# A change to a kernel

A Trainium2 kernel in Tile. Each change is traced through the code before it is run; then its result is given, and at the end why.

## The inputs

From the reference program:

~~~python
kernel_name = 'mk_macaron_d4_jaxref_r8_8a83c4'
~~~

The reference program's inputs, by name, type and shape:

~~~text
L0_attn_x: float32 [8, 512, 128]
L0_attn_Wqkv: float32 [384, 128]
L0_attn_bqkv: float32 [384]
L0_attn_Wr: float32 [257, 8]
L0_attn_br: float32 [257]
L0_ffn_gate_w: float32 [8, 128]
L0_ffn_experts_gate_up: float32 [8, 352, 128]
L0_ffn_experts_down: float32 [8, 128, 176]
L0_ffn_shared_gate_w: float32 [352, 128]
L0_ffn_shared_up_w: float32 [352, 128]
L0_ffn_shared_down_w: float32 [128, 352]
L0_ffn_shared_expert_gate_w: float32 [1, 128]
L1_attn_Wq: float32 [128, 128]
L1_attn_Wk: float32 [128, 128]
L1_attn_Wv: float32 [128, 1024]
L1_attn_Wo: float32 [1024, 128]
L1_ffn_in_proj_w: float32 [384, 128]
L1_ffn_in_proj_b: float32 [384]
L1_ffn_out_w: float32 [128, 128]
L1_ffn_out_b: float32 [128]
L1_ffn_ln1_g: float32 [128]
L1_ffn_ln1_b: float32 [128]
L1_ffn_router_w: float32 [8, 128]
L1_ffn_router_b: float32 [8]
L1_ffn_w1: float32 [8, 128, 128]
L1_ffn_b1: float32 [8, 128]
L1_ffn_w2: float32 [8, 128, 128]
L1_ffn_b2: float32 [8, 128]
L1_ffn_ln2_g: float32 [128]
L1_ffn_ln2_b: float32 [128]
L2_attn_Wq: float32 [128, 128]
L2_attn_Wv: float32 [128, 128]
L2_attn_Wc: float32 [128, 128]
L2_attn_Wp1: float32 [128, 128]
L2_attn_Wp2: float32 [128, 128]
L2_attn_identity: float32 [128]
L2_ffn_router_w: float32 [8, 128]
L2_ffn_expert_fc: float32 [8, 128, 512]
L2_ffn_expert_proj: float32 [8, 128, 512]
L3_attn_Wq: float32 [16, 8, 128]
L3_attn_bq: float32 [16, 8]
L3_attn_Wk: float32 [16, 8, 128]
L3_attn_bk: float32 [16, 8]
L3_attn_Wv: float32 [16, 8, 128]
L3_attn_bv: float32 [16, 8]
L3_attn_Wo: float32 [128, 128]
L3_attn_bo: float32 [128]
L3_ffn_router_w: float32 [64, 128]
L3_ffn_w_gate: float32 [64, 128, 96]
L3_ffn_w_up: float32 [64, 128, 96]
L3_ffn_w_down: float32 [64, 96, 128]
L3_ffn_ws_gate_up: float32 [128, 192]
L3_ffn_ws_down: float32 [96, 128]
~~~

## The kernel

This version passes the check below. Parts that the changes do not touch are left out, as marked.

~~~python
import math
from contextlib import ExitStack, contextmanager
import numpy as np
import concourse.bass as bass
import concourse.tile as tile
from concourse import bass_utils, mybir
from concourse.masks import make_identity
from concourse._compat import with_exitstack
F32 = mybir.dt.float32
I32 = mybir.dt.int32
AF = mybir.ActivationFunctionType
ALU = mybir.AluOpType
AX = mybir.AxisListType
P = 128
D = 128
NB = 8
BT = 512
NT = 32
NTOK = NB * BT
NH = 16
HD = 8
NF0 = 14
# ... lines 23 to 28 stand in the diff
NREL = 257
SCALE = 1.0 / math.sqrt(HD)
C_REV, C_INC, C_KEY, C_IOTA, C_MASK, C_ONE8, C_ALL = 0, 8, 16, 48, 560, 688, 692
def interleave(main, side):
    n = len(main)
    done = 0
    for i, step in enumerate(main):
        step()
        want = (len(side) * (i + 1)) // n
        while done < want:
            side[done]()
            done += 1
def bc(ap, axis, n):
    u = ap.unsqueeze(axis)
    shape = list(u.shape)
    shape[axis] = n
    return u.to_broadcast(shape)
class Slot:
    def __init__(self, flat):
        self.flat = flat
        self.off = 0
    def view(self, shape):
        n = int(np.prod(shape[1:]))
        ap = self.flat[0 : shape[0], self.off : self.off + n]
        self.off += n
        if len(shape) == 3:
            ap = ap.rearrange("p (a b) -> p a b", b=shape[2])
        return ap
class Net:
    def __init__(self, ctx, tc, ins, out):
        self.tc, self.nc, self.ins, self.out = tc, tc.nc, ins, out
        nc = self.nc
        self.const = ctx.enter_context(tc.tile_pool(name="const", bufs=1))
        self.small = ctx.enter_context(tc.tile_pool(name="small", bufs=2))
        self.dram = ctx.enter_context(
            tc.tile_pool(name="dram", bufs=4, space=bass.MemoryType.DRAM)
        )
        const = self.const
        self.X = const.tile([P, NT, D], F32, name="X")
        for b in range(NB):
            nc.scalar.dma_start(
                out=self.X[:, 4 * b : 4 * b + 4, :],
                in_=ins["x"][b].rearrange("(j p) c -> p j c", p=P),
            )
        self.ident = const.tile([P, P], F32, name="ident")
        make_identity(nc, self.ident)
        self.cst = const.tile([P, C_ALL], F32, name="cst")
        nc.scalar.dma_start(out=self.cst, in_=ins["cst"])
        self.sel8 = const.tile([8, 8, P], F32, name="sel8")
        nc.scalar.dma_start(out=self.sel8, in_=ins["sel8"])
        self.mhalf = const.tile([P, 8], F32, name="mhalf")
        nc.gpsimd.memset(self.mhalf, -0.5)
        self.slots = {"a": const.tile([P, 9104], F32, name="slot_a")}
        self.w = {}
    def load(self, slot, names):
        s = Slot(self.slots[slot])
        for name in names:
            src = self.ins[name]
            v = s.view(src.shape)
            self.nc.sync.dma_start(out=v, in_=src)
            self.w[name] = v
        return s
    def big(self):
        return self.psum.tile([P, 2, BT], F32, name="ps_big", tag="big")
    def mid(self):
        return self.psum.tile([P, BT], F32, name="ps_mid", tag="mid")
    def acc(self):
        return self.psum.tile([P, BT], F32, name="ps_acc", tag="acc")
    @contextmanager
    def banks(self):
        with self.tc.tile_pool(name="psum", bufs=2, space=bass.MemoryType.PSUM) as p:
# ... lines 100 to 103 left out
    def turned(self):
        with self.tc.tile_pool(name="turned", bufs=1) as p:
            self.XT = p.tile([P, NB, BT], F32, name="XT")
            yield
        self.XT = None
    def sm(self, shape, tag):
        return self.small.tile(shape, F32, name=tag, tag=tag)
    def xblk(self, b):
        return self.X[:, 4 * b : 4 * b + 4, :]
    def normalize(self, src, dst, eps=EPS_LN):
        nc = self.nc
        n = len(src)
        mv = self.sm([P, n, 2], "ln_mv")
        for j in range(n):
            st = self.sm([P, 6], "ln_st")
            nc.vector.bn_stats(st, src[j])
            nc.vector.bn_aggr(mv[:, j, :], st)
        rs = self.sm([P, n], "ln_rs")
        nc.vector.tensor_scalar(rs, mv[:, :, 1], eps, None, ALU.add)
        nc.gpsimd.tensor_tensor(out=rs, in0=rs, in1=self.mhalf[:, 0:n], op=ALU.pow)
        for j in range(n):
            nc.vector.tensor_scalar(
                dst[:, j, :], src[j], mv[:, j, 0:1], rs[:, j : j + 1],
                ALU.subtract, ALU.mult,
            )
    def transpose4(self, src, dst, engine="act"):
        nc = self.nc
        ps = self.mid()
        for j in range(4):
            nc.tensor.transpose(ps[:, j * P : (j + 1) * P], src[:, j, :], self.ident)
        if engine == "act":
            nc.scalar.copy(dst, ps)
        else:
            nc.vector.tensor_copy(dst, ps)
    def ln_steps(self, pool, b):
        box = {}
        def s0():
            box["xn"] = pool.tile([P, 4, D], F32, name="xn", tag="xn", bufs=1)
            self.normalize([self.X[:, 4 * b + j, :] for j in range(4)], box["xn"])
        def s1():
            self.transpose4(box["xn"], self.XT[:, b, :])
        return [s0, s1]
    def add_from_features(self, pool, ps, b, coef):
        nc = self.nc
        o = pool.tile([P, BT], F32, name="oT", tag="oT")
        nc.scalar.copy(o, ps)
        pt = self.mid()
        for j in range(4):
            nc.tensor.transpose(
                pt[:, j * P : (j + 1) * P], o[:, j * P : (j + 1) * P], self.ident
            )
        x = self.xblk(b).rearrange("p j c -> p (j c)")
        nc.vector.scalar_tensor_tensor(x, pt, coef, x, ALU.mult, ALU.add)
    def softmax8(self, lg, n, extra=None):
        nc = self.nc
        nm = self.sm([P, n], "r_nm")
        nc.vector.tensor_reduce(nm, lg, AX.X, ALU.max, negate=True)
        d = self.sm([P, n, 9], "r_d")
        nc.vector.tensor_tensor(d[:, :, 0:8], lg, bc(nm, 2, 8), ALU.add)
        if extra is None:
            nc.scalar.activation(d[:, :, 0:8], d[:, :, 0:8], AF.Exp)
        else:
            nc.vector.tensor_scalar(d[:, :, 8:9], extra, -1.0, None, ALU.mult)
            nc.scalar.activation(d, d, AF.Exp)
        s = self.sm([P, n, 2], "r_s")
        nc.vector.tensor_reduce(s[:, :, 0:1], d[:, :, 0:8], AX.X, ALU.add)
        if extra is None:
            nc.vector.reciprocal(s[:, :, 0:1], s[:, :, 0:1])
        else:
            nc.vector.tensor_scalar(s[:, :, 1:2], d[:, :, 8:9], 1.0, None, ALU.add)
            nc.vector.reciprocal(s, s)
        p = self.sm([P, n, 8], "r_p")
        nc.vector.tensor_tensor(p, d[:, :, 0:8], s[:, :, 0:1].to_broadcast([P, n, 8]), ALU.mult)
        return p, s
    def first_max(self, p, n, tag):
        nc = self.nc
        m = self.sm([P, n], "r_m")
        nc.vector.tensor_reduce(m, p, AX.X, ALU.max)
        key = self.sm([P, n, 8], "r_key")
        nc.vector.tensor_tensor(key, p, bc(m, 2, 8), ALU.is_equal)
        nc.vector.tensor_tensor(key, key, bc(self.cst[:, C_REV : C_REV + 8], 1, n), ALU.mult)
        nc.vector.tensor_reduce(m, key, AX.X, ALU.max)
        sel = self.sm([P, n, 8], tag)
        nc.vector.tensor_tensor(sel, key, bc(m, 2, 8), ALU.is_equal)
        return sel
    def top2(self, p, n):
        nc = self.nc
        s1 = self.first_max(p, n, "r_s1")
        p2 = self.sm([P, n, 8], "r_p2")
        nc.vector.scalar_tensor_tensor(p2, s1, -2.0, p, ALU.mult, ALU.add)
        s2 = self.first_max(p2, n, "r_s2")
        nc.vector.tensor_tensor(s1, s1, s2, ALU.add)
        return s1
    def ffn0(self):
        nc, w = self.nc, self.w
        with self.tc.tile_pool(name="f0", bufs=2) as pool:
            wts = {}
            def prep(b):
                box = {}
                def logits():
                    ps = self.mid()
                    for j in range(4):
                        nc.tensor.matmul(
                            out=ps[:, j * 9 : j * 9 + 9],
                            lhsT=self.XT[:, b, j * P : (j + 1) * P],
                            rhs=w["f0_gate"], start=True, stop=True,
                        )
                    lg = self.sm([P, 4, 9], "r_lg")
# ... lines 212 to 216 left out
                def route():
                    p, s = box["p"], box["s"]
                    mask = self.top2(p, 4)
                    w9 = self.sm([P, 4, 9], "r_w9")
                    nc.vector.tensor_tensor(w9[:, :, 0:8], p, mask, ALU.mult)
                    nc.vector.tensor_copy(w9[:, :, 8:9], s[:, :, 1:2])
                    box["w9"] = w9
                def weights():
                    ps = self.mid()
                    for j in range(4):
                        nc.tensor.transpose(
                            ps[0:9, j * P : (j + 1) * P], box["w9"][:, j, :], self.ident
# ... lines 229 to 231 left out
                    wts[b] = wt
                return self.ln_steps(pool, b) + [logits, soft, route, weights]
            def main(b):
                box = {"h": {}}
                def up(c):
                    gu = self.big()
                    cs = slice(c * P, (c + 1) * P)
                    nc.tensor.matmul(out=gu[:, 0, :], lhsT=w["f0_g"][:, cs], rhs=self.XT[:, b, :], start=True, stop=True)
                    nc.tensor.matmul(out=gu[:, 1, :], lhsT=w["f0_u"][:, cs], rhs=self.XT[:, b, :], start=True, stop=True)
                    wb = self.mid()
                    nc.tensor.matmul(out=wb, lhsT=w["f0_sel"][:, cs], rhs=wts[b], start=True, stop=True)
                    sg = pool.tile([P, BT], F32, name="sg", tag="sg")
                    nc.scalar.activation(sg, gu[:, 0, :], AF.Silu)
                    nc.vector.tensor_tensor(sg, sg, gu[:, 1, :], ALU.mult)
                    h = pool.tile([P, BT], F32, name="h", tag="h")
                    nc.vector.tensor_tensor(h, sg, wb, ALU.mult)
                    box["h"][c] = h
                def down(c):
                    if c == 0:
                        box["acc"] = self.acc()
                    nc.tensor.matmul(
                        out=box["acc"], lhsT=w["f0_d"][:, c, :], rhs=box["h"].pop(c),
                        start=(c == 0), stop=(c == NF0 - 1),
                    )
                def step(c):
# ... lines 257 to 260 left out
                    if c == NF0:
                        self.add_from_features(pool, box["acc"], b, 0.5)
# ... lines 263 to 265 left out
            for b in range(NB):
                interleave(main(b), prep(b + 1) if b + 1 < NB else [])
    def attention0(self):
        nc, w = self.nc, self.w
        with ExitStack() as ctx:
            pool = ctx.enter_context(self.tc.tile_pool(name="at0", bufs=2))
            psum = ctx.enter_context(self.tc.tile_pool(name="ps0", bufs=2, space=bass.MemoryType.PSUM))
            NU = NB * 4
# ... lines 274 to 282 left out
            nc.vector.tensor_scalar(kb[:, 0, :], w["a0_bk"], SCALE, None, ALU.mult)
            nc.vector.tensor_scalar(kb[:, 1, :], kb[:, 0, :], rdiff[:, 0:1], None, ALU.add)
# ... lines 285 to 292 left out
            zero = pool.tile([P, 8, 129], F32, name="zero", bufs=1)
            nc.gpsimd.memset(zero, 0.0)
            rows_ = []
            for n in range(4):
                d = self.dram.tile([2, 4, P, BT], F32, name="rel_rows%d" % n, tag="rel_rows%d" % n, bufs=1)
                nc.sync.dma_start(out=d[:, :, :, 383:512].rearrange("k i p u -> p (k i) u"), in_=zero)
                rows_.append(d)
            Q, K, KF, E, S, PT, ACC, XN, XT = {}, {}, {}, {}, {}, {}, {}, {}, {}
            def norm(b):
                XN[b] = pool.tile([P, 4, D], F32, name="xn", tag="xn", bufs=1)
                self.normalize([self.X[:, 4 * b + j, :] for j in range(4)], XN[b])
            def turn_x(b):
# ... lines 305 to 308 left out
                XT[b] = pool.tile([P, BT], F32, name="XT", tag="XT")
# ... lines 310 to 327 left out
            def keys(u):
                b, t = divmod(u, 4)
                ps = one()
                nc.tensor.matmul(out=ps, lhsT=w["a0_k"][:, t, :], rhs=XT[b], start=True, stop=True)
                kt = pool.tile([P, BT], F32, name="KT", tag="KT")
                nc.scalar.activation(kt, ps, AF.Identity, bias=kb[:, 0, t : t + 1], scale=SCALE)
                kf = pool.tile([P, 256], F32, name="KF", tag="KF")
                nc.scalar.activation(kf, ps[:, 0:256], AF.Identity, bias=kb[:, 1, t : t + 1], scale=SCALE)
                K[u], KF[u] = kt, kf
# ... lines 337 to 365 left out
            def fetch(m):
                d, pb = rows_[m % 4], pbs[m % 3]
                for k in range(2):
                    o = d.offset + k * 4 * P * BT
                    ends = bass.AP(d.tensor, o + 255, [[BT - 1, P], [3 * P * BT - P, 2], [1, 256]])
                    nc.sync.dma_start(
                        out=pb[:, k, 0:1024].rearrange("p (e c) -> p e c", e=2)[:, :, 0:256], in_=ends
                    )
                    inner = bass.AP(d.tensor, o + P * BT + 127, [[BT - 1, P], [P * BT, 2], [1, 384]])
                    pi = pb[:, k, 768 : 768 + 896]
                    nc.sync.dma_start(
                        out=bass.AP(pi.tensor, pi.offset, [list(pi.ap[0]), [512, 2], [1, 384]]), in_=inner
                    )
            def scores(n):
                m, i = divmod(n, 4)
                u, hp = divmod(m, 2)
                qt, kt, kf = Q[u], K[u], KF[u]
# ... lines 383 to 409 left out
            def turn(n):
# ... lines 411 to 414 left out
                for k in range(2):
# ... lines 416 to 418 left out
                    dst, src = PT[m][:, k, :, i * P : (i + 1) * P], ps.rearrange("p (j i) -> p j i", j=4)
# ... lines 420 to 458 left out
            def at(n, f):
# ... lines 460 to 481 left out
    def attention1(self):
        nc, w = self.nc, self.w
        with ExitStack() as ctx:
            pool = ctx.enter_context(self.tc.tile_pool(name="at1", bufs=2))
            psum = ctx.enter_context(self.tc.tile_pool(name="ps1", bufs=2, space=bass.MemoryType.PSUM))
# ... lines 487 to 490 left out
            def mid():
                return psum.tile([P, BT], F32, name="ps_mid", tag="mid", bufs=2)
# ... lines 493 to 505 left out
            Q, K, Q2, PT, ACC, OT, V, SUMS, XN, XT = {}, {}, {}, {}, {}, {}, {}, {}, {}, {}
            def norm(b):
                XN[b] = pool.tile([P, 4, D], F32, name="xn", tag="xn", bufs=1)
                self.normalize([self.X[:, 4 * b + j, :] for j in range(4)], XN[b])
            def turn_x(b):
# ... lines 511 to 514 left out
                XT[b] = pool.tile([P, BT], F32, name="XT", tag="XT", bufs=1)
# ... lines 516 to 533 left out
            def keys(u):
                b, t = divmod(u, 4)
                ps = mid()
                nc.tensor.matmul(out=ps, lhsT=w["a1_k"][:, t, :], rhs=XT[b], start=True, stop=True)
                kt = pool.tile([P, BT], F32, name="KT", tag="KT", bufs=3)
                nc.scalar.activation(kt, ps, AF.Identity, bias=self.cst[:, C_ONE8 : C_ONE8 + 1], scale=1.0)
                K[u] = kt
# ... lines 541 to 640 left out
            def at(n, f):
# ... lines 642 to 668 left out
    def attention3(self):
        nc, w = self.nc, self.w
        with ExitStack() as ctx:
            pool = ctx.enter_context(self.tc.tile_pool(name="at3", bufs=2))
            psum = ctx.enter_context(self.tc.tile_pool(name="ps3", bufs=1, space=bass.MemoryType.PSUM))
# ... lines 674 to 676 left out
            def big():
                return psum.tile([P, 2, BT], F32, name="ps_big", tag="big", bufs=3)
            def mid():
                return psum.tile([P, BT], F32, name="ps_mid", tag="mid", bufs=1)
            def acc():
                return psum.tile([P, BT], F32, name="ps_acc", tag="acc", bufs=1)
# ... lines 683 to 708 left out
            def keys(u):
                b, t = divmod(u, 4)
                ps = mid()
                nc.tensor.matmul(out=ps, lhsT=w["a3_k"][:, t, :], rhs=self.XT[:, b, :], start=True, stop=True)
                kt = pool.tile([P, BT], F32, name="KT", tag="KT", bufs=3)
                nc.scalar.activation(kt, ps, AF.Identity, bias=w["a3_bk"][:, t : t + 1], scale=1.0)
                K[u] = kt
# ... lines 716 to 814 left out
            def at(n, f):
# ... lines 816 to 839 left out
    def ffn1(self):
        nc, w = self.nc, self.w
        scale = 1.0 / math.sqrt(HD)
        with self.tc.tile_pool(name="f1", bufs=1) as pool, self.tc.tile_pool(name="f1b", bufs=2) as pool2:
# ... lines 844 to 847 left out
            def prep(bt):
# ... lines 849 to 879 left out
                def soft():
# ... lines 881 to 885 left out
                    flat = sc.rearrange("p t s h -> p (t s h)")
# ... lines 887 to 910 left out
                def project(hf):
# ... lines 912 to 914 left out
                    hs = slice(4 * hf, 4 * hf + 4)
# ... lines 916 to 930 left out
                def turned(hf):
                    hs = slice(4 * hf, 4 * hf + 4)
                    self.transpose4(box["h"][:, hs, :], box["ht"][:, hs, :].rearrange("p t b -> p (t b)"))
                steps += [lambda: project(0), lambda: project(1), lambda: turned(0), lambda: turned(1)]
                def router():
# ... lines 936 to 941 left out
                    nc.vector.tensor_tensor(
                        lg, ps[:, 0:64].rearrange("p (t e) -> p t e", e=8), bc(w["f1_rb"], 1, 8), ALU.add
                    )
                    box["lg"] = lg
                def route():
                    p, _ = self.softmax8(box["lg"], 8)
                    mask = self.top2(p, 8)
                    nc.vector.tensor_tensor(mask, mask, bc(self.cst[:, C_INC : C_INC + 8], 1, 8), ALU.mult)
                    m = self.sm([P, 8], "r_am")
                    nc.vector.tensor_reduce(m, mask, AX.X, ALU.max)
                    a = self.sm([P, 8, 8], "r_a")
                    nc.vector.tensor_tensor(a, mask, bc(m, 2, 8), ALU.is_equal)
                    box["a"] = a
                def assign():
                    at = pool2.tile([8, 8, P], F32, name="at", tag="at")
                    for hf in range(2):
                        ps = self.mid()
                        for j in range(4):
                            nc.tensor.transpose(
                                ps[0:8, j * P : (j + 1) * P], box["a"][:, 4 * hf + j, :], self.ident
                            )
                        nc.vector.tensor_copy(
                            at[:, 4 * hf : 4 * hf + 4, :].rearrange("p t b -> p (t b)"), ps[0:8, :]
                        )
                    made[bt] = (box["h"], box["ht"], at)
                return steps + [router, route, assign]
            def main(bt):
                h, ht, at = made.pop(bt)
                steps = []
                def half(hf):
                    hs = slice(4 * hf, 4 * hf + 4)
                    x = ht[:, hs, :].rearrange("p t b -> p (t b)")
                    a = at[:, hs, :].rearrange("p t b -> p (t b)")
                    box = {}
                    def up(e):
                        ps = self.big()
                        nc.tensor.matmul(out=ps[:, 0, :], lhsT=w["f1_w1"][:, e, :], rhs=x, start=True, stop=True)
                        nc.tensor.matmul(out=ps[:, 1, :], lhsT=self.sel8[:, e, :], rhs=a, start=True, stop=True)
                        he = pool2.tile([P, BT], F32, name="he", tag="he")
                        nc.scalar.activation(he, ps[:, 0, :], AF.Gelu, bias=w["f1_b1"][:, e : e + 1], scale=1.0)
                        hm = pool2.tile([P, BT], F32, name="hm", tag="hm")
                        nc.vector.tensor_tensor(hm, he, ps[:, 1, :], ALU.mult)
                        box[e] = hm
                    def down(e):
                        if e == 0:
                            box["acc"] = self.acc()
                            nc.tensor.matmul(out=box["acc"], lhsT=w["f1_b2"], rhs=a, start=True, stop=False)
                        nc.tensor.matmul(
                            out=box["acc"], lhsT=w["f1_w2"][:, e, :], rhs=box.pop(e), start=False, stop=(e == 7)
# ... lines 991 to 996 left out
                    def close0():
                        o = pool2.tile([P, BT], F32, name="oT", tag="oT")
                        nc.scalar.copy(o, box["acc"])
                        box["o"] = o
                    def close1():
                        ps = self.mid()
                        for j in range(4):
                            nc.tensor.transpose(
                                ps[:, j * P : (j + 1) * P], box["o"][:, j * P : (j + 1) * P], self.ident
                            )
                        r = pool2.tile([P, 4, D], F32, name="r2", tag="r2")
                        nc.vector.tensor_tensor(
                            r.rearrange("p t c -> p (t c)"), ps,
                            h[:, hs, :].rearrange("p t c -> p (t c)"), ALU.add,
                        )
                        y = pool2.tile([P, 4, D], F32, name="y2", tag="y2")
                        self.normalize([r[:, j, :] for j in range(4)], y)
                        affine(y, "f1_g2", "f1_b2n")
                        xs = self.X.rearrange("p (t b) c -> p t b c", b=4)[:, hs, bt, :]
                        nc.vector.scalar_tensor_tensor(xs, y, 0.5, xs, ALU.mult, ALU.add)
# ... lines 1017 to 1020 left out
            for bt in range(4):
                interleave(main(bt), prep(bt + 1) if bt < 3 else [])
    def polar_steps(self, pool):
# ... lines 1024 to 1027 left out
        def begin(m):
# ... lines 1029 to 1032 left out
            nc.vector.tensor_reduce(ss, sq, AX.X, ALU.add)
# ... lines 1034 to 1038 left out
            nc.vector.tensor_scalar(y[:, 0, :], x, ss, None, ALU.mult)
            nc.vector.tensor_scalar(y[:, 1, :], xt, ss, None, ALU.mult)
            st[m] = y
        def step(m, n):
# ... lines 1043 to 1050 left out
            nc.vector.tensor_scalar(q, ps[:, P : 2 * P], c, None, ALU.mult)
            nc.vector.scalar_tensor_tensor(q, g, b, q, ALU.mult, ALU.add)
            nc.vector.scalar_tensor_tensor(q, self.ident, a, q, ALU.mult, ALU.add)
            nc.tensor.matmul(out=ps[:, 2 * P : 3 * P], lhsT=y[:, 1, :], rhs=q, start=True, stop=True)
            nc.tensor.matmul(out=ps[:, 3 * P : 4 * P], lhsT=q, rhs=y[:, 1, :], start=True, stop=True)
            last = n == len(coef) - 1
            if last:
# ... lines 1058 to 1066 left out
    def ffn2(self, with_polar):
        nc, w = self.nc, self.w
        with self.tc.tile_pool(name="f2", bufs=2) as pool:
            wts = {}
            extra = self.polar_steps(pool) if with_polar else []
            def prep(b):
                box = {}
                def logits():
                    ps = self.mid()
                    for j in range(4):
                        nc.tensor.matmul(
                            out=ps[:, j * 8 : j * 8 + 8], lhsT=self.XT[:, b, j * P : (j + 1) * P],
                            rhs=w["f2_rt"], start=True, stop=True,
                        )
                    lg = self.sm([P, 4, 8], "r_lg4")
# ... lines 1082 to 1087 left out
                def weights():
                    ps = self.mid()
                    for j in range(4):
                        nc.tensor.transpose(ps[0:8, j * P : (j + 1) * P], box["a"][:, j, :], self.ident)
                    wt = pool.tile([8, BT], F32, name="wt", tag="wt")
                    nc.vector.tensor_copy(wt, ps[0:8, :])
                    wts[b] = wt
                return self.ln_steps(pool, b) + [logits, soft, route, weights]
            def main(b):
                box = {}
                def gate(e):
                    mb = self.mid()
                    nc.tensor.matmul(out=mb, lhsT=self.sel8[:, e, :], rhs=wts[b], start=True, stop=True)
                    xm = pool.tile([P, BT], F32, name="xm", tag="xm")
                    nc.vector.tensor_tensor(xm, self.XT[:, b, :], mb, ALU.mult)
                    box["x", e] = xm
                def up(u):
                    e, hf = divmod(u, 2)
                    ps = self.big()
                    for c in range(2):
                        c0 = e * 512 + (2 * hf + c) * P
# ... lines 1109 to 1113 left out
                    nc.vector.tensor_tensor(r[:, 0, :], r[:, 0, :], ps[:, 0, :], ALU.mult)
                    nc.gpsimd.tensor_tensor(out=r[:, 1, :], in0=r[:, 1, :], in1=r[:, 1, :], op=ALU.mult)
                    box["h", u] = r
                def down(u):
                    if u == 0:
                        box["acc"] = self.acc()
                    r = box.pop(("h", u))
                    for c in range(2):
                        nc.tensor.matmul(
                            out=box["acc"], lhsT=w["f2_pj"][:, 2 * u + c, :], rhs=r[:, c, :],
                            start=(u == 0 and c == 0), stop=(u == 15 and c == 1),
                        )
                def step(u):
# ... lines 1127 to 1134 left out
                    if u == 16:
                        self.add_from_features(pool, box["acc"], b, 0.5)
# ... lines 1137 to 1139 left out
            for b in range(NB):
                side = prep(b + 1) if b + 1 < NB else []
                n0, n1 = len(extra) * b // NB, len(extra) * (b + 1) // NB
                interleave(main(b), side + extra[n0:n1])
    def attn2(self):
        nc, w = self.nc, self.w
        with self.tc.tile_pool(name="a2", bufs=1) as pool, self.tc.tile_pool(name="a2b", bufs=2) as pool2:
# ... lines 1147 to 1151 left out
            seq = [pool.tile([P, NB, n], F32, name="seq%d" % i) for i, n in enumerate(lens)]
            s0 = seq[0]
            nc.vector.tensor_copy(s0[:, :, 0:1], bc(w["a2_id"], 1, NB))
            for s in self.ln_steps(pool2, 0):
                s()
            for b in range(NB):
                if b + 1 < NB:
                    for s in self.ln_steps(pool2, b + 1):
                        s()
                ps = self.mid()
                nc.tensor.matmul(out=ps, lhsT=w["a2_q"], rhs=self.XT[:, b, :], start=True, stop=True)
                nc.scalar.copy(s0[:, b, 1:], ps)
            def combine(dst, left, right, n):
                bs = max(1, min(NB, BT // n))
                st = {}
                def first(b0):
                    bsl = slice(b0, b0 + bs)
                    z = self.big()
                    z0 = z[:, 0, 0 : bs * n].rearrange("p (b n) -> p b n", n=n)
                    nc.tensor.matmul(out=z0, lhsT=self.pt[:, 0, :], rhs=left[:, bsl, :], start=True, stop=False)
                    nc.tensor.matmul(out=z0, lhsT=self.pt[:, 1, :], rhs=right[:, bsl, :], start=False, stop=True)
                    sq = pool2.tile([P, BT], F32, name="sq", tag="sq")
                    nc.scalar.activation(sq[:, 0 : bs * n], z[:, 0, 0 : bs * n], AF.Square)
                    st[b0] = (z, sq)
                def second(b0):
                    bsl = slice(b0, b0 + bs)
                    z, sq = st.pop(b0)
# ... lines 1179 to 1181 left out
                    nc.scalar.activation(sq[:, 0 : bs * n], z[:, 1, 0 : bs * n], AF.Sqrt, bias=eps, scale=1.0)
                    rs = pool2.tile([P, BT], F32, name="rs", tag="rs")
                    nc.vector.reciprocal(rs[:, 0 : bs * n], sq[:, 0 : bs * n])
                    nc.vector.tensor_tensor(
                        dst[:, bsl, :], z[:, 0, 0 : bs * n].rearrange("p (b n) -> p b n", n=n),
                        rs[:, 0 : bs * n].rearrange("p (b n) -> p b n", n=n), ALU.mult,
                    )
                starts = list(range(0, NB, bs))
                first(starts[0])
                for i, b0 in enumerate(starts):
                    if i + 1 < len(starts):
                        first(starts[i + 1])
                    second(b0)
            for i in range(len(lens) - 1):
                n = lens[i + 1]
                combine(seq[i + 1], seq[i][:, :, 0 : 2 * n : 2], seq[i][:, :, 1 : 2 * n : 2], n)
            for i in range(len(lens) - 2, -1, -1):
                n = (lens[i] - 1) // 2
                if n > 0:
                    rest = seq[i][:, :, 2 : 2 * n + 1 : 2]
                    combine(rest, seq[i + 1][:, :, 0:n], rest, n)
                m = lens[i + 1]
                nc.gpsimd.tensor_copy(seq[i][:, :, 1 : 2 * m : 2], seq[i + 1])
            for b in range(NB):
                ps = self.mid()
                nc.tensor.matmul(out=ps, lhsT=w["a2_v"], rhs=self.XT[:, b, :], start=True, stop=True)
                ym = pool2.tile([P, BT], F32, name="ym", tag="ym")
                nc.vector.tensor_tensor(ym, s0[:, b, 1:], ps, ALU.mult)
                po = self.acc()
                for j in range(4):
                    nc.tensor.matmul(
                        out=po[:, j * D : (j + 1) * D], lhsT=ym[:, j * P : (j + 1) * P], rhs=w["a2_c"],
                        start=True, stop=True,
                    )
                x = self.xblk(b).rearrange("p j c -> p (j c)")
                nc.vector.tensor_tensor(x, x, po, ALU.add)
# ... lines 1218 to 1232 stand in the diff
                def turn():
                    self.transpose4(box["xw"][:, :, 0:D], self.XT[:, b, :])
                def logits():
                    ps = self.mid()
                    for j in range(4):
                        nc.tensor.matmul(
                            out=ps[:, j * NE3 : (j + 1) * NE3], lhsT=self.XT[:, b, j * P : (j + 1) * P],
                            rhs=w["f3_rt"], start=True, stop=True,
                        )
                    lg = ps[:, 0 : 4 * NE3].rearrange("p (n e) -> p n e", e=NE3)
                    nm = self.sm([P, 4], "r_nm")
                    nc.vector.tensor_reduce(nm, lg, AX.X, ALU.max, negate=True)
                    p = pool2.tile([P, 4, NE3], F32, name="p", tag="p")
                    nc.vector.tensor_tensor(p, lg, bc(nm, 2, NE3), ALU.add)
                    nc.scalar.activation(p, p, AF.Exp)
                    box["p"] = p
                def choose():
                    p = box["p"]
                    s = self.sm([P, 4, 1], "r_s4")
                    nc.vector.tensor_reduce(s, p, AX.X, ALU.add)
                    nc.vector.reciprocal(s, s)
                    nc.vector.tensor_tensor(p, p, s.to_broadcast([P, 4, NE3]), ALU.mult)
                    m8 = self.sm([P, 4, 8], "r_m8")
                    mk = pool2.tile([P, 4, NE3], F32, name="mk", tag="mk")
                    for j in range(4):
                        nc.vector.max(out=m8[:, j, :], in_=p[:, j, :])
                        nc.vector.match_replace(
                            out=mk[:, j, :], in_to_replace=m8[:, j, :], in_values=p[:, j, :], imm_value=-1.0
                        )
                    nc.vector.tensor_scalar(mk, mk, 0.0, None, ALU.is_lt)
                    nc.vector.tensor_tensor(p, p, mk, ALU.mult)
                    nc.vector.tensor_reduce(s, p, AX.X, ALU.add)
                    nc.vector.reciprocal(s, s)
                    nc.vector.tensor_tensor(
                        box["xw"][:, :, D:XW], p, s.to_broadcast([P, 4, NE3]), ALU.mult
                    )
# ... lines 1269 to 1306 stand in the diff
                    t = pool2.tile(list(src.shape), F32, name=name, tag=name)
                    nc.sync.dma_start(out=t, in_=src)
                    wts[n, name] = t
            def fetch(n):
                xg = pool2.tile([P, 4, XW], F32, name="xg", tag="xg", bufs=3)
                for q in range(4):
                    nc.gpsimd.indirect_dma_start(
# ... lines 1314 to 1331 stand in the diff
                        nc.tensor.matmul(
                            out=gu[0:F3, k, e * CAP : (e + 1) * CAP], lhsT=wts[n, name][:, e, :],
                            rhs=xt[:, e * CAP : (e + 1) * CAP], start=True, stop=True,
                        )
                h = pool2.tile([F3, BT], F32, name="hx", tag="hx")
                nc.scalar.activation(h, gu[0:F3, 0, :], AF.Silu)
                nc.vector.tensor_tensor(h, h, gu[0:F3, 1, :], ALU.mult)
                po = self.acc()
                for e in range(8):
                    k, q = e % 2, e // 2
                    nc.tensor.matmul(
# ... lines 1343 to 1389 stand in the diff
        )
    L0 = ["f0_gate", "f0_g", "f0_u", "f0_d", "f0_sel", "a0_q", "a0_k", "a0_v", "a0_bq", "a0_bk", "a0_bv", "a0_r"]
    L1 = ["f1_in", "f1_inb", "f1_out", "f1_outb", "f1_g1", "f1_b1n", "f1_rt", "f1_rb", "f1_w1", "f1_b1", "f1_w2",
          "f1_b2", "f1_g2", "f1_b2n", "a1_q", "a1_k", "a1_v", "a1_o"]
    L2 = ["f2_rt", "f2_fc", "f2_pj", "a2_q", "a2_v", "a2_c", "a2_p1", "a2_p1t", "a2_p2", "a2_p2t", "a2_id"]
    L3 = ["f3_rt", "f3_s", "f3_sd", "a3_q", "a3_k", "a3_v", "a3_bq", "a3_bk", "a3_bv", "a3_o", "a3_bo"]
    def ready2(self):
        nc = self.nc
        self.ones = self.const.tile([P, P], F32, name="ones")
        nc.gpsimd.memset(self.ones, 1.0)
        self.mean = self.const.tile([P, P], F32, name="mean")
        nc.gpsimd.memset(self.mean, 1.0 / D)
        self.pt = self.const.tile([P, 2, P], F32, name="pt")
    def run(self):
        self.ready2()
        self.load("a", self.L0)
        with self.turned(), self.banks():
            self.ffn0()
        self.attention0()
        with self.tc.tile_pool(name="late", bufs=1) as late:
            self.slots["b"] = late.tile([P, 6816], F32, name="slot_b")
            self.load("b", self.L1)
            with self.turned(), self.banks():
                self.ffn0()
            self.load("a", self.L2)
            with self.banks():
# ... lines 1416 to 1433 left out
def kernel_body(ctx: ExitStack, tc: tile.TileContext, ins: dict, out: bass.AP):
    Net(ctx, tc, ins, out).run()
# ... lines 1436 to 1450 left out
def layout(inputs):
# ... lines 1452 to 1454 left out
    cst = np.zeros((P, C_ALL), f4)
    cst[:, C_REV : C_REV + 8] = 8 - np.arange(8)
    cst[:, C_INC : C_INC + 8] = 1 + np.arange(8)
    cst[:, C_KEY : C_KEY + NT] = NTOK - (np.arange(NT)[None, :] * P + np.arange(P)[:, None])
    cst[:, C_IOTA : C_IOTA + BT] = np.arange(BT)
    cst[:, C_MASK : C_MASK + P] = np.where(np.arange(P)[None, :] > np.arange(P)[:, None], NEG, 0.0)
    cst[HD::32, C_ONE8] = 1.0
    o["cst"] = cst
# ... lines 1463 to 1465 left out
    gu = i["L0_ffn_experts_gate_up"]
    n = gu.shape[1] // 2
    g = np.concatenate([gu[:, :n].reshape(-1, D), i["L0_ffn_shared_gate_w"]])
    u = np.concatenate([gu[:, n:].reshape(-1, D), i["L0_ffn_shared_up_w"]])
# ... lines 1470 to 1506 left out
    o["f2_pj"] = i["L2_ffn_expert_proj"].transpose(0, 2, 1).reshape(NT, P, D).transpose(1, 0, 2)
# ... lines 1508 to 1518 left out
    o["f3_s"], o["f3_sd"] = i["L3_ffn_ws_gate_up"], i["L3_ffn_ws_down"]
# ... lines 1520 to 1523 left out
def kernel(**inputs):
# ... lines 1525 to 1528 left out
    arrays, ins = {}, {}
    for name, a in laid.items():
        arrays[f"in_{name}_dram"] = a
        ins[name] = nc.dram_tensor(f"in_{name}_dram", a.shape, mybir.dt.from_np(a.dtype), kind="ExternalInput").ap()
    out = nc.dram_tensor("out_0_dram", (NB, BT, D), F32, kind="ExternalOutput").ap()
    with tile.TileContext(nc) as tc:
        kernel_body(tc, ins, out)
    r = _run(nc, [arrays], core_ids=[0])
    return r.results[0]["out_0_dram"]
~~~

## The check

Each version is built for the chip and then run in the instruction-level simulator with its race detector on. The run must end, and the outputs must be finite and agree with the reference within bounds. A version can fail by a data race, a semaphore race, a deadlock, NaN or inf, wrong values, a read of memory that it has not written, or a refusal by the build. The simulator fills memory that was never written with NaN and refuses most reads of bytes that still belong to an earlier tile. Tile gives a tile its slot at its first write; tiles of one tag take their slots in the order in which the code first writes them, while other ready work may be reordered; a deadlock over slots is found when the kernel is built.

## Change 1, to the kernel above

~~~diff
--- before.py
+++ after.py
@@ -23,6 +23,7 @@
 EPS_LN = 1e-5
 EPS_RMS = 1e-8
 NEG = -1e30
+ROUND = 1.5 * 2.0**23
 NE3 = 64
 F3 = 96
 CAP = 64
@@ -1218,15 +1219,32 @@
     def ffn3(self, last):
         nc, w = self.nc, self.w
         XW = D + NE3
+        K3 = 8
+        ROWS = K3 * NTOK
+        HALF = NTOK // 2
         with self.tc.tile_pool(name="f3", bufs=1) as pool, self.tc.tile_pool(name="f3b", bufs=2) as pool2:
             table = self.dram.tile([NTOK + 1, XW], F32, name="table", tag="table", bufs=2)
-            zero = pool.tile([1, XW], F32, name="zero")
+            parts = self.dram.tile([ROWS + NTOK, D], F32, name="parts", tag="parts", bufs=1)
+            zero = pool.tile([P, 16 * D], F32, name="zero")
             nc.gpsimd.memset(zero, 0.0)
-            nc.sync.dma_start(out=table[NTOK : NTOK + 1, :], in_=zero)
-            kt = pool.tile([NE3, NTOK], F32, name="kt", tag="wide")
+            nc.sync.dma_start(out=table[NTOK : NTOK + 1, :], in_=zero[0:1, 0:XW])
+            kt = pool.tile([P, HALF], F32, name="kt")
+            upper = pool.tile([P, P], F32, name="upper")
+            nc.vector.tensor_scalar(upper, self.cst[:, C_MASK : C_MASK + P], 0.0, None, ALU.is_lt)
+            eight = pool.tile([1, NE3], F32, name="eight")
+            nc.gpsimd.memset(eight, float(K3))
+            left = pool.tile([P, NB], F32, name="left")
+            for b in range(NB):
+                nc.gpsimd.memset(left[:, b : b + 1], float(K3 * (NTOK - b * BT)))
+            def clear(n):
+                for k in range(2):
+                    r = slice((2 * n + k) * 16 * P, (2 * n + k + 1) * 16 * P)
+                    nc.scalar.dma_start(out=parts[r, :].rearrange("(p k) c -> p (k c)", k=16), in_=zero)
             def route(b):
                 box = {}
+                hf = slice(64 * (b // 4), 64 * (b // 4) + 64)
                 def norm():
+                    clear(b)
                     xw = pool2.tile([P, 4, XW], F32, name="xw", tag="xw", bufs=3)
                     box["xw"] = xw
                     self.normalize([self.X[:, 4 * b + j, :] for j in range(4)], xw[:, :, 0:D])
@@ -1269,38 +1287,107 @@
                     nc.sync.dma_start(
                         out=table[b * BT : (b + 1) * BT, :].rearrange("(j p) c -> p j c", p=P), in_=box["xw"]
                     )
-                    key = self.cst[:, C_KEY + 4 * b : C_KEY + 4 * b + 4]
-                    nc.gpsimd.tensor_tensor(out=mk, in0=mk, in1=bc(key, 2, NE3), op=ALU.mult)
                     box["mk"] = mk
-                def keys():
+                def turn_mask():
                     ps = self.mid()
                     for j in range(4):
-                        nc.tensor.transpose(ps[0:NE3, j * P : (j + 1) * P], box["mk"][:, j, :], self.ident)
-                    nc.scalar.copy(kt[:, b * BT : (b + 1) * BT], ps[0:NE3, :])
-                return [norm, turn, logits, choose, keys]
+                        nc.tensor.matmul(
+                            out=ps[hf, j * P : (j + 1) * P], lhsT=box["mk"][:, j, :], rhs=self.ident,
+                            start=True, stop=True,
+                        )
+                    box["mt"] = pool2.tile([P, BT], F32, name="mt", tag="mt")
+                    nc.scalar.copy(box["mt"][hf, :], ps[hf, :])
+                def keys():
+                    mt = box["mt"]
+                    ps = self.mid()
+                    nc.tensor.matmul(out=ps[hf, :], lhsT=upper[hf, hf], rhs=mt[hf, :], start=True, stop=False)
+                    nc.tensor.matmul(
+                        out=ps[hf, :], lhsT=eight, rhs=self.cst[0:1, C_IOTA : C_IOTA + BT], start=False, stop=True
+                    )
+                    less = pool2.tile([P, BT], F32, name="less", tag="less")
+                    nc.scalar.activation(less[hf, :], ps[hf, :], AF.Identity, bias=left[hf, b : b + 1], scale=-1.0)
+                    nc.gpsimd.tensor_tensor(
+                        out=kt[hf, (b % 4) * BT : (b % 4 + 1) * BT], in0=less[hf, :], in1=mt[hf, :], op=ALU.mult
+                    )
+                return [norm, turn, logits, choose, turn_mask, keys]
             steps = [route(b) for b in range(NB)]
-            for i in range(NB + 4):
-                for k in range(4, -1, -1):
+            for i in range(NB + 5):
+                for k in range(5, -1, -1):
                     if 0 <= i - k < NB:
                         steps[i - k][k]()
+            part = pool.tile([P, CAP], F32, name="part")
+            both = pool.tile([NE3, 2 * CAP], F32, name="both")
             first = pool.tile([NE3, CAP], F32, name="first")
+            def largest(dst, src, r):
+                m8 = dst[:, 8 * r : 8 * r + 8]
+                nc.vector.max(out=m8, in_=src)
+                if r < CAP // 8 - 1:
+                    nc.vector.match_replace(out=src, in_to_replace=m8, in_values=src, imm_value=0.0)
+            sh = {}
+            def shared_up(b):
+                gu = self.big()
+                for k in range(2):
+                    nc.tensor.matmul(
+                        out=gu[0:F3, k, :], lhsT=w["f3_s"][:, k * F3 : (k + 1) * F3], rhs=self.XT[:, b, :],
+                        start=True, stop=True,
+                    )
+                h = pool2.tile([F3, BT], F32, name="hs", tag="hs")
+                u = pool2.tile([F3, BT], F32, name="us", tag="us")
+                nc.scalar.activation(h, gu[0:F3, 0, :], AF.Silu)
+                nc.scalar.copy(u, gu[0:F3, 1, :])
+                nc.gpsimd.tensor_tensor(out=h, in0=h, in1=u, op=ALU.mult)
+                sh[b] = h
+            def shared_down(b):
+                h = sh.pop(b)
+                a = self.acc()
+                for j in range(4):
+                    nc.tensor.matmul(
+                        out=a[:, j * D : (j + 1) * D], lhsT=h[:, j * P : (j + 1) * P], rhs=w["f3_sd"],
+                        start=True, stop=True,
+                    )
+                o = pool2.tile([P, BT], F32, name="so", tag="so")
+                nc.scalar.activation(o, a, AF.Copy, scale=0.5)
+                x = self.xblk(b).rearrange("p j c -> p (j c)")
+                nc.gpsimd.tensor_tensor(out=x, in0=x, in1=o, op=ALU.add)
+            def shared(b):
+                if b < NB:
+                    shared_up(b)
+                if b > 0:
+                    shared_down(b - 1)
+            interleave(
+                [lambda r=r: largest(part, kt, r) for r in range(CAP // 8)],
+                [lambda b=b: shared(b) for b in range(NB + 1)],
+            )
+            ps = self.mid()
+            nc.tensor.matmul(out=ps[0:NE3, 0:CAP], lhsT=self.ident[:, 64:128], rhs=part, start=True, stop=True)
+            nc.vector.tensor_copy(both[:, 0:CAP], part[0:NE3, :])
+            nc.vector.tensor_copy(both[:, CAP:], ps[0:NE3, 0:CAP])
             for r in range(CAP // 8):
-                m8 = first[:, 8 * r : 8 * r + 8]
-                nc.vector.max(out=m8, in_=kt)
-                if r < CAP // 8 - 1:
-                    nc.vector.match_replace(out=kt, in_to_replace=m8, in_values=kt, imm_value=0.0)
-            nc.vector.tensor_scalar(first, first, -1.0, float(NTOK), ALU.mult, ALU.add)
+                largest(first, both, r)
+            nc.vector.tensor_scalar(first, first, -1.0, float(ROWS), ALU.mult, ALU.add)
             ps = self.mid()
             nc.tensor.transpose(ps[0:CAP, 0:NE3], first, self.ident[0:NE3, 0:NE3])
-            tok = pool.tile([P, NE3 // 2], F32, name="tok")
+            row = pool.tile([P, NE3 // 2], F32, name="row")
             pair = ps[0:CAP, 0:NE3].rearrange("p (q two) -> p q two", two=2)
             for k in range(2):
-                nc.vector.tensor_copy(tok[64 * k : 64 * k + 64, :], pair[:, :, k])
+                nc.vector.tensor_copy(row[64 * k : 64 * k + 64, :], pair[:, :, k])
             idx = pool.tile([P, NE3 // 2], I32, name="idx")
-            nc.vector.tensor_copy(idx, tok)
-            y = pool.tile([P, NE3 // 2, D], F32, name="y", tag="wide")
-            ws = pool.tile([P, NE3 // 2], F32, name="ws")
-            wts, xgs = {}, {}
+            below = pool.tile([P, NE3 // 2], F32, name="below")
+            nc.vector.tensor_scalar(below, row, 1.0 / K3, -0.4375, ALU.mult, ALU.add)
+            nc.vector.tensor_scalar(below, below, ROUND, None, ALU.add)
+            nc.vector.tensor_scalar(below, below, -ROUND, None, ALU.add)
+            nc.vector.tensor_copy(idx, below)
+            spare = pool.tile([P, NE3 // 2], F32, name="spare")
+            nc.vector.tensor_scalar(
+                spare, self.cst[:, C_KEY : C_KEY + NT], -1.0, float(NTOK), ALU.mult, ALU.add
+            )
+            free = pool.tile([P, NE3 // 2], F32, name="free")
+            nc.vector.tensor_scalar(free, row, float(ROWS), None, ALU.is_ge)
+            nc.vector.tensor_tensor(free, free, spare, ALU.mult)
+            nc.vector.tensor_tensor(row, row, free, ALU.add)
+            dest = pool.tile([P, NE3 // 2], I32, name="dest")
+            nc.vector.tensor_copy(dest, row)
+            wts, xgs, wss = {}, {}, {}
             def weights(n):
                 for name in ("f3_g", "f3_u", "f3_d"):
                     src = self.ins[name][n]
@@ -1314,18 +1401,17 @@
                         out=xg[:, q, :], out_offset=None, in_=table[:, :],
                         in_offset=bass.IndirectOffsetOnAxis(ap=idx[:, 4 * n + q : 4 * n + q + 1], axis=0),
                     )
-                for k in range(2):
-                    for q in range(4):
-                        e = 8 * n + 2 * q + k
-                        nc.gpsimd.tensor_copy(
-                            ws[64 * k : 64 * k + 64, 4 * n + q : 4 * n + q + 1],
-                            xg[64 * k : 64 * k + 64, q, D + e : D + e + 1],
-                        )
                 xgs[n] = xg
             def experts(n):
                 xg = xgs.pop(n)
                 xt = pool2.tile([P, BT], F32, name="xgt", tag="xgt")
                 self.transpose4(xg[:, :, 0:D], xt)
+                ws = self.sm([P, 4], "ws")
+                flat = xg.rearrange("p q c -> p (q c)")
+                for k in range(2):
+                    at = D + 8 * n + k
+                    rows = slice(64 * k, 64 * k + 64)
+                    nc.vector.tensor_copy(ws[rows, :], flat[rows, at : at + 3 * (XW + 2) + 1 : XW + 2])
                 gu = self.big()
                 for k, name in enumerate(("f3_g", "f3_u")):
                     for e in range(8):
@@ -1343,47 +1429,40 @@
                         out=po[64 * k : 64 * k + 64, q * D : (q + 1) * D],
                         lhsT=h[:, e * CAP : (e + 1) * CAP], rhs=wts[n, "f3_d"][:, e, :], start=True, stop=True,
                     )
-                nc.vector.tensor_tensor(
-                    y[:, 4 * n : 4 * n + 4, :], po.rearrange("p (q d) -> p q d", d=D),
-                    bc(ws[:, 4 * n : 4 * n + 4], 2, D), ALU.mult,
-                )
+                y = pool2.tile([P, 4, D], F32, name="y", tag="y", bufs=3)
+                nc.vector.tensor_tensor(y, po.rearrange("p (q d) -> p q d", d=D), bc(ws, 2, D), ALU.mult)
+                group = "f3_parts%d" % last
+                for q in range(4):
+                    i = nc.gpsimd.indirect_dma_start(
+                        out=parts[:, :],
+                        out_offset=bass.IndirectOffsetOnAxis(ap=dest[:, 4 * n + q : 4 * n + q + 1], axis=0),
+                        in_=y[:, q, :], in_offset=None,
+                    )
+                    i = getattr(i, "ins", i)
+                    self.tc.declare_no_dep(i, group=group, reason="rows of different slots")
+                    self.tc.add_to_no_dep_group(group, i)
             weights(0)
             fetch(0)
+            fetch(1)
             for n in range(8):
                 if n + 1 < 8:
                     weights(n + 1)
-                    fetch(n + 1)
+                if n + 2 < 8:
+                    fetch(n + 2)
                 experts(n)
-            def shared(b):
-                gu = self.big()
-                for k in range(2):
-                    nc.tensor.matmul(
-                        out=gu[0:F3, k, :], lhsT=w["f3_s"][:, k * F3 : (k + 1) * F3], rhs=self.XT[:, b, :],
-                        start=True, stop=True,
-                    )
-                h = pool2.tile([F3, BT], F32, name="hs", tag="hs")
-                nc.scalar.activation(h, gu[0:F3, 0, :], AF.Silu)
-                nc.vector.tensor_tensor(h, h, gu[0:F3, 1, :], ALU.mult)
-                return h
-            hs = shared(0)
-            for b in range(NB):
-                a = self.acc()
-                nc.tensor.matmul(out=a, lhsT=w["f3_sd"], rhs=hs, start=True, stop=False)
-                tb = self.sm([P, NE3 // 2], "tb")
-                nc.vector.tensor_scalar(tb, tok, float(-b * BT), None, ALU.add)
-                for q in range(NE3 // 2):
-                    oh = pool2.tile([P, BT], F32, name="oh", tag="oh", bufs=3)
-                    nc.vector.tensor_scalar(
-                        oh, self.cst[:, C_IOTA : C_IOTA + BT], tb[:, q : q + 1], None, ALU.is_equal
-                    )
-                    nc.tensor.matmul(
-                        out=a, lhsT=y[:, q, :], rhs=oh, start=False, stop=(q == NE3 // 2 - 1)
-                    )
-                if b + 1 < NB:
-                    hs = shared(b + 1)
-                self.add_from_features(pool2, a, b, 0.5)
-                if last:
-                    self.store(b)
+        with self.tc.tile_pool(name="f3c", bufs=2) as pool:
+            for t in range(NT):
+                c = pool.tile([P, K3, D], F32, name="co", tag="co", bufs=6)
+                nc.sync.dma_start(
+                    out=c.rearrange("p j d -> p (j d)"),
+                    in_=parts[t * P * K3 : (t + 1) * P * K3, :].rearrange("(p j) d -> p (j d)", j=K3),
+                )
+                r = pool.tile([P, D], F32, name="cr", tag="cr")
+                nc.vector.tensor_reduce(r, c.rearrange("p j d -> p d j"), AX.X, ALU.add)
+                x = self.X[:, t, :]
+                nc.vector.scalar_tensor_tensor(x, r, 0.5, x, ALU.mult, ALU.add)
+                if last and t % 4 == 3:
+                    self.store(t // 4)
     def store(self, b):
         self.nc.scalar.dma_start(
             out=self.out[b].rearrange("(j p) c -> p j c", p=P), in_=self.xblk(b)
~~~

### Trace

1. Hunks in order.
 - `ROUND = 1.5 * 2.0**23`.
 - ffn3 head: DRAM tile `parts` [36864, 128], `zero` [128, 2048], `kt` [128, 2048], `upper`, `eight`, `left`, and `clear(n)` on the scalar queue.
 - Routing: `norm` calls `clear(b)`; the `mk` key multiply goes; `turn_mask` and `keys` use PSUM tag mid and tags `mt`, `less`; the pipeline grows from 5 to 6 stages.
 - Selection: `part`, `both`, `first`; the shared expert moves here and adds into X (tags hs, us, so, big, acc).
 - Indices: `row`, `below`, `idx`, `spare`, `free`, `dest`.
 - Experts: `ws` in the small pool, `y` with 3 slots, scatters into `parts` under a no-dep group, `fetch` two ahead.
 - Combine: pool f3c, tag co with 6 slots, tag cr; the one-hot matmuls are removed.

2. Does `clear` cover every row that is read? A slice is 16*P = 2048 rows. n=0 covers 0..4095, n=3 covers 12288..16383, n=7 covers 28672..32767. That is exactly ROWS = 8*4096 = 32768. `(p k) c -> p (k c)` with k=16 gives [128, 2048], the shape of `zero`. Rows 32768..36863 are not cleared; the combine reads only up to 32*1024 = 32768, so they are never read. `zero[0:1, 0:XW]` is 192 of 2048 columns. Closed.

3. Key values. C_MASK is NEG where column > partition, so `upper[p,i]` = 1 for i > p. As lhsT it gives, for expert m, the number of chosen experts below m within the 64-block. For b=4 `upper[64:128, 64:128]` has the same triangle. `eight` times iota adds 8*i. The activation gives `left - (8i + cnt)` = 32768 - (8*token + cnt). For b=0, i=0, cnt=0 it is 32768; for b=7, i=511, cnt=7 it is 4096 - 4088 - 7 = 1. The smallest real key stays above the zero of unchosen entries. All are integers below 2^24. `mk` is 0/1 from `is_lt`, eight entries per token barring ties, so cnt is 0..7.

4. Partition halves. For b=0..3 `hf` is 0..63, for b=4..7 it is 64..127. `mt` and `less` are written and read only in `hf`. `kt` columns (b%4)*512 fill all of 0..2047 in both halves. No unwritten byte is read. GpSimd reads `less` and `mt` from SBUF, not PSUM, as required.

5. PSUM in `turn_mask` and `keys`. Four start=True matmuls go to disjoint 128-column parts of a bank and each is complete alone; clearing the bits loses no data. In `keys`, the start=True matmul clears the quadrants of `hf` and the second adds over the same 512 columns. Do the two collide for b>=4? The first contracts rows 64..127, the second row 0, so they lie in different row tiles and write one bank. The Trainium skill's PSUM page warns that two writes from different row tiles of one tiling mode into one bank × quadrant collide. Here K=64 and K=1 do not obviously form one mode (64 rows against at most 32). The skill does not say what happens across modes. This stays the open hardware risk; for b<4 both start at row 0.

6. Pipeline slots. At trip i, stages run 5 down to 0. `keys(b)` reads `mt` before `turn_mask(b+1)` writes the next. `turn_mask(b)` precedes `choose(b+1)`, so two `mk` slots suffice. `xw` of b is last read in `choose` at i=b+3, before `norm(b+3)` takes the third-older slot. At i=12 only k=5, b=7 runs; range(NB + 5) reaches it. Closed.

7. Selection. `part` takes the top 64 of each half row; the top 64 of the union lie in the two lists. `ident[:, 64:128]` as lhsT moves partitions 64+m to m, with values at most 16384, exact. Repeated zeros are replaced by zero. `first` becomes the row, or 32768 for an empty slot.

8. Shared expert. `want` = 9*(i+1)//8 reaches 9 at i=7, so all nine calls are made. Call 0 is up(0), call 1 up(1) and down(0), call 8 down(7). Two `hs` slots hold. The output is h^T times `f3_sd` [96,128], token-major, scaled 0.5 and added to X after every `norm` was written in program order; Tile orders that read before the write. XT is complete by then. Values agree with the old 0.5 path.

9. Rounding. row/8 - 0.4375 for row 8t+c lies from t-0.4375 to t+0.4375. Adding 12582912 rounds to spacing 1, the second instruction subtracts it: t. The empty row gives 4095.5625, hence 4096, the zero row of `table`. `spare` is NTOK - C_KEY = q*128+p, unique in 0..4095, so empty slots go to distinct rows 32768..36863. The indirect bound 36864 holds, and destinations are unique, as the DMA page requires inside one scatter.

10. `ws` indexing. Expert 8n+2q+k at slot q sits at q*192+128+8n+2q+k = at + 194q. For n=7, k=1: at=185, last index 767, stop 768, and the flat length is 768. In bounds. Both partition halves of `ws` are written before `bc(ws, 2, D)`.

11. `fetch` ahead. At n=0 xg 0, 1, 2 occupy three slots; at n=1 `fetch(3)` takes slot 0, whose readers in `experts(0)` are already written. Weights hold two. No slot cycle.

12. Scatters. Are clear, scatter and combine ordered? The group is meant to name only the scatters, so clears and combine loads stay outside it. Scatters touch disjoint rows by steps 3 and 9, so lost mutual order harms nothing. How the builder keeps the load's dependency on all 32 scatters is not visible in printed lines. `y` reuse after 3 slots is a dependency on y, not on the group's DRAM writes. The group name differs by `last`, separating the two calls.

13. Combine. Load t reads rows 1024t.., partition p gets 8*(128t+p)+j, matching X[:, t, :]. The reduce over j adds at most eight contributions and cleared zeros. t=3 stores block 0, t=31 block 7. Tokens dropped by capacity leave zero rows.

14. Space, bytes per partition. Const: 16384+512+2768+4096+32+36416+512+512+1024 = 62256. slot_b 27264, XT 16384, small about 5952: 111856. f3: 8192+8192+512+256+32+256+512+256+768 = 18976. f3b: xw 9216, p and mk 4096, mt, less, hs, us, so 20480, weights 20480, xg 9216, xgt and hx 8192, y 6144 = 77824. Sum 208656 against about 212,800. It fits by about 4,100 on the printed tiles. PSUM stays at 4+2+2 banks.

15. Weighing. Arithmetic, bounds, slots and shapes all close. The riskiest new access is the group of scatters into `parts` followed by the combine loads; unique `dest` rows from `spare` close the overlap between scatters, while the order to the loads rests on the group covering scatters only. Behind it come the row-tile pair in `keys` and the tight space. No printed line leads to a failure, so the forecast is a pass with those reservations.

Verdict before the run: it passes the check (chance of passing: 69 in 100).

### Result

The version passed the check. It also gave the right result on a Trainium2 chip.

## Why change 1 passed

A near version was refused by the build:

~~~text
ValueError: I-28541: Engine Pool is invalid for TensorScalarPtr instruction. Must be DVE. A scalar_tensor_tensor runs only on the Vector engine (DVE), and the compiler refuses the program. Use nc.vector.scalar_tensor_tensor
  line 1508, in kernel_body: Net(ctx, tc, ins, out).run()
  line 1502, in run: self.ffn3(False)
  line 1314, in ffn3: steps[i - k][k]()
  line 1305, in keys: nc.gpsimd.scalar_tensor_tensor(
~~~

From that version to this one:

~~~diff
--- before.py
+++ after.py
@@ -24,4 +24,5 @@
 EPS_RMS = 1e-8
 NEG = -1e30
+ROUND = 1.5 * 2.0**23
 NE3 = 64
 F3 = 96
@@ -1233,4 +1234,7 @@
             eight = pool.tile([1, NE3], F32, name="eight")
             nc.gpsimd.memset(eight, float(K3))
+            left = pool.tile([P, NB], F32, name="left")
+            for b in range(NB):
+                nc.gpsimd.memset(left[:, b : b + 1], float(K3 * (NTOK - b * BT)))
             def clear(n):
                 for k in range(2):
@@ -1302,8 +1306,7 @@
                     )
                     less = pool2.tile([P, BT], F32, name="less", tag="less")
-                    nc.scalar.activation(less[hf, :], ps[hf, :], AF.Copy, scale=-1.0)
-                    nc.gpsimd.scalar_tensor_tensor(
-                        kt[hf, (b % 4) * BT : (b % 4 + 1) * BT], less[hf, :], float(K3 * (NTOK - b * BT)),
-                        mt[hf, :], ALU.add, ALU.mult,
+                    nc.scalar.activation(less[hf, :], ps[hf, :], AF.Identity, bias=left[hf, b : b + 1], scale=-1.0)
+                    nc.gpsimd.tensor_tensor(
+                        out=kt[hf, (b % 4) * BT : (b % 4 + 1) * BT], in0=less[hf, :], in1=mt[hf, :], op=ALU.mult
                     )
                 return [norm, turn, logits, choose, turn_mask, keys]
@@ -1370,6 +1373,9 @@
                 nc.vector.tensor_copy(row[64 * k : 64 * k + 64, :], pair[:, :, k])
             idx = pool.tile([P, NE3 // 2], I32, name="idx")
-            nc.vector.tensor_copy(idx, row)
-            nc.vector.tensor_scalar(idx, idx, 3, None, ALU.logical_shift_right)
+            below = pool.tile([P, NE3 // 2], F32, name="below")
+            nc.vector.tensor_scalar(below, row, 1.0 / K3, -0.4375, ALU.mult, ALU.add)
+            nc.vector.tensor_scalar(below, below, ROUND, None, ALU.add)
+            nc.vector.tensor_scalar(below, below, -ROUND, None, ALU.add)
+            nc.vector.tensor_copy(idx, below)
             spare = pool.tile([P, NE3 // 2], F32, name="spare")
             nc.vector.tensor_scalar(
~~~

The easiest place to break is the key product in `keys`. The key is 32768 − (8·token + count), multiplied by the mask, and the change puts that product on GpSimd. The near version did add and multiply in one `nc.gpsimd.scalar_tensor_tensor(`. The build refused it with "Engine Pool is invalid for TensorScalarPtr instruction. Must be DVE", raised from `keys`. That rule comes from the message.

This version moves the addition into ScalarE: `AF.Identity, bias=left[hf, b : b + 1], scale=-1.0`, with `left` filled by the new memsets. It leaves GpSimd a plain `nc.gpsimd.tensor_tensor(... op=ALU.mult)` on SBUF operands. The value is unchanged: 32768 for block 0, token 0, count 0, down to 4096 − 4088 − 7 = 1.

The build stopped inside `keys`, before the old integer shift on `idx` was traced, so whether that shift was faulty is not run. Its replacement is sound by the code: row/8 − 0.4375 stays within 0.4375 of the token. The empty value 32768 gives 4095.5625, which rounds to 4096, the zero row. `spare` sends empty slots to distinct rows 32768 to 36863, outside what the combine reads.

The trace in hindsight. Steps 3, 9 and 13 decided the values: key range, token rounding, unique rows and the read range. The byte sum of 208656, leaving about 4,100, recounts on the printed tiles.

The gap is in step 4, which checks that GpSimd reads SBUF but not that the operation itself is allowed on Pool, the point where the near version fell. Step 12 leaves the order from scatters to combine loads to unseen builder behaviour. The simulator pass with its race detector settles it for the checker. Step 5's doubt about row tiles of different heights in one bank did not show as a wrong result in the chip run reported; that run states no general rule.

To carry over. When elementwise work moves to GpSimd, check that the engine accepts the instruction itself as well as its memory operands: a fused `scalar_tensor_tensor` is refused there, while an add folded into a ScalarE bias plus a GpSimd `tensor_tensor` multiply built and passed.
